# A change to a kernel

A Trainium2 kernel in raw Bass. Each change is traced through the code before it is run; then its result is given, and at the end why.

## The inputs

From the reference program:

~~~python
kernel_name = 'mk_xattn_ffn_d1_seqx_r2_4e2d91'
~~~

The reference program's inputs, by name, type and shape:

~~~text
x: float32 [8, 512, 2048]
ctx_4096: float32 [8, 512, 2048]
L0_xattn_Wt: float32 [512, 512]
L0_xattn_Wp: float32 [512, 512]
L0_xattn_Wg: float32 [512, 512]
L0_xattn_Wz: float32 [512, 64]
L0_xattn_gn_w: float32 [512]
L0_xattn_gn_b: float32 [512]
L0_ffn_up: float32 [16, 128, 512]
L0_ffn_down: float32 [16, 512, 128]
L0_ffn_perm: int32 [2048]
~~~

## The kernel

This version passes the check below. Parts that the changes do not touch are left out, as marked.

~~~python
from collections import Counter, defaultdict
from contextlib import ExitStack
import concourse.bass as bass
from concourse import mybir
F32 = mybir.dt.float32
F32R = mybir.dt.float32r
I32 = mybir.dt.int32
U32 = mybir.dt.uint32
ALU = mybir.AluOpType
ACT = mybir.ActivationFunctionType
AXIS = mybir.AxisListType
B = 8
C = 512
D = 2048
P = 128
NT = C // P
W = 512
NQ = D // W
ND = D // P
NM = 4
EPS = 1e-5
NRAW = 3
NFB = 6
TURN = [(15.9, 19.0, 22.3, 25.5)] + [(10.2, 15.0, 19.6, 24.2)] * 6
SBT = 5
UPS = (0, 2, 3)
S_EARLY = ([(-1 + 0.2 * dt, 0.5 + 0.2 * dt) for dt in range(4)],
           [(2.0, 2.5), (2.25, 2.75), (3.0, 3.25), (3.5, 3.75)])
S_LOAD = (-7.5, -6, -4.5, -2.8, -1, 3.2, 4.8, 6.8)
S_LATE = {4: 2.55, 5: 2.8, 6: 3.3, 7: 4.4}
def units(i):
    if i == 0:
        return []
    half = [8 * (i % 2) + h for h in range(8)]
    if i == 1:
        return [(h, [0]) for h in half]
    ws = [(h, [i - 2, i - 1]) for h in half]
    if i == B - 1:
# ... lines 39 to 41 left out
        ws += [(h, [i]) for h in range(ND) if h not in other[4:]]
    return ws
class Counts:
    def __init__(self):
        self.n = Counter()
        self.at = {}
    def up(self, signal, *key, sem=None, by=1):
        sem = sem or signal
        assert (signal, *key) not in self.at, (signal, key)
        self.n[sem] += by
        self.at[(signal, *key)] = (sem, self.n[sem])
        return (sem, self.n[sem])
    def dma(self, signal, *key, sem=None, count=1):
        return self.up(signal, *key, sem=sem, by=16 * count)
def plan():
    n = Counts()
    at, order, free, slot = n.at, [], {}, {}
# ... lines 59 to 61 left out
    def put(t, stage, *a):
        tasks.append((t, len(tasks), stage, a))
    def take(*buffers):
        return [t for k in buffers for t in held.pop(k, [])]
    def give(token, *buffers):
        for k in buffers:
            held[k].append(token)
    def ring(what, size):
        k = nxt[what] % size
        nxt[what] += 1
        return k
    def banks(k):
        return ("PP", k, 0), ("PP", k, 1)
    def parts(i):
        return (1, 2) if i == 0 or i % 2 else (2, 1)
    def s_half(i, dt):
        k = (dt + 2 * (i == 1)) % 4
        return ("R", 0 if k < 2 else parts(i)[0], k % 2)
    def y_unit(i, q):
        u, v = parts(i)
        return u if q % 2 else v
    def load_s(i, j):
        k = slot["s", i, j] = ring("raw", NRAW)
        free["s", i, j] = take(("raw", k))
        n.dma("s", i, j, sem=f"raw{k}", count=2)
        order.append(("load_s", i, j))
    def s_hi(i, dt):
        free["shi", i, dt] = take(s_half(i, dt))
        slot["half", i, dt] = s_half(i, dt)[1:]
        give(n.up("shi", i, dt), ("raw", slot["s", i, dt // 2]))
        order.append(("s_hi", i, dt))
    def s_lo(i, dt):
        give(n.up("slo", i, dt), ("raw", slot["s", i, dt // 2]))
        order.append(("s_lo", i, dt))
    def s_mm(i, dt, c1):
        if dt == 0:
            free["sb", i, c1] = take(("PP", c1 // 2, c1 % 2))
        t = n.up("smm", i, dt, c1)
        if c1 == NT - 1:
            give(t, s_half(i, dt))
        order.append(("s_mm", i, dt, c1))
    def load_x(i, ct):
        free["x", i, ct] = take(("X", ct))
        n.dma("x", i, ct, sem=f"xin{ct}")
        order.append(("load_x", i, ct))
    def bn_x(i, ct, q):
        n.up("bn1", i, ct, q)
        order.append(("bn_x", i, ct, q))
    def aggr_x(i):
        for ct in range(NT):
            n.up("mv1", i, ct)
        free["nmu", i] = take(("nmu",))
        n.up("nmu", i)
        order.append(("aggr_x", i))
    def root_x(i):
        free["rs1", i] = take(("rs1",))
        n.up("ve1", i)
        n.up("rs1", i)
        order.append(("root_x", i))
    def load_c(i, q):
        k = slot["c", i, q] = ring("raw", NRAW)
        free["c", i, q] = take(("raw", k))
        n.dma("c", i, q, sem=f"raw{k}")
        order.append(("load_c", i, q))
    def y_hi(i, q):
        u = slot["y", i, q] = y_unit(i, q)
        free["yhi", i, q] = take(("R", u, 0), ("R", u, 1))
        give(n.up("yhi", i, q), ("raw", slot["c", i, q]))
        order.append(("y_hi", i, q))
    def y_lo(i, q):
        give(n.up("ylo", i, q), ("raw", slot["c", i, q]))
        order.append(("y_lo", i, q))
    def add_c(i, q, ct):
        give(n.up("xc", i, q, ct), ("raw", slot["c", i, q]))
        order.append(("add_c", i, q, ct))
    def sum_c(i):
        free["scol", i] = take(("scol",))
        n.up("sst", i, 0)
        n.up("sst", i, 1)
        order.append(("sum_c", i))
    def store_sum(i):
        give(n.dma("vs", i), ("scol",))
        order.append(("store_sum", i))
    def spread_sum(i):
        free["sb", i] = take(("FB", SBT))
        n.dma("sb", i, sem="sbt")
        order.append(("spread_sum", i))
    def s_fix(i, c1):
        t = n.up("sfix", i, c1)
        if c1 == NT - 1:
            give(t, ("FB", SBT), ("nmu",))
        order.append(("s_fix", i, c1))
    def s_evh(i, c1):
        if c1 == 0:
            free["sev", i] = take(("R", 0, 0), ("R", 0, 1))
        t = n.up("sevh", i, c1)
        give(t, ("PP", c1 // 2, c1 % 2))
        order.append(("s_evh", i, c1))
    def s_evl(i, c1):
        t = n.up("sevl", i, c1)
        give(t, ("PP", c1 // 2, c1 % 2))
        if c1 == NT - 1:
            give(t, ("rs1",))
        order.append(("s_evl", i, c1))
    def y_mm(i, q, ot):
        free["y", i, q, ot] = take(("PP", 2 + ot // 2, ot % 2))
        t = n.up("ymm", i, q, ot)
        if ot == NT - 1:
            give(t, ("R", slot["y", i, q], 0), ("R", slot["y", i, q], 1))
        order.append(("y_mm", i, q, ot))
    def y_ev(i, q, pr):
        free["z", i, q, pr] = take(("Z", q, 2 * pr), ("Z", q, 2 * pr + 1))
        give(n.up("yev", i, q, pr), *banks(2 + pr))
        order.append(("y_ev", i, q, pr))
    def bn_y(i, q, ot):
        n.up("bny", i, q, ot)
        order.append(("bn_y", i, q, ot))
    def aggr_y(i):
        free["mvy", i] = take(("mvy",))
        for ot in range(NT + 1):
            n.up("mvy", i, ot)
        order.append(("aggr_y", i))
    def load_wph(i):
        free["wphl", i] = take(("HX",))
        n.dma("wphl", i)
        order.append(("load_wph", i))
    def load_wpl(i):
        u = parts(i)[1]
        free["wpll", i] = take(("R", u, 0), ("R", u, 1))
        n.dma("wpll", i)
        order.append(("load_wpl", i))
    def load_wg(i):
        k = slot["wg", i] = ring("raw", NRAW)
        free["wg", i] = take(("raw", k))
        n.dma("wg", i, sem=f"raw{k}")
        order.append(("load_wg", i))
    def v_mm(i, ot):
        free["v", i, ot] = take(("PP", ot // 2, ot % 2))
        t = n.up("vmm", i, ot)
        if ot == NT - 1:
            u = parts(i)[1]
            give(t, ("HX",), ("R", 0, 0), ("R", 0, 1))
            give(t, *([("R", u, 0), ("R", u, 1)] if i else [("G", 0), ("G", 1)]))
        order.append(("v_mm", i, ot))
    def v_att(i, ot):
        if ot == 0:
            free["att", i] = take(("att",))
        t = n.up("att", i, ot)
        give(t, ("PP", ot // 2, ot % 2))
        if ot == NT - 1:
            give(t, ("raw", slot["wg", i]))
        order.append(("v_att", i, ot))
    def g_bank(i):
        return (3, 1) if i == 0 else (1, 1)
    def g_mean_mm(i):
        free["gm", i] = take(("PP", *g_bank(i)))
        give(n.up("gmm", i, 0), ("att",))
        order.append(("g_mean_mm", i))
    def g_mean(i):
        for what in ("gm", "diff", "square", "sum", "att"):
            t = n.up("gst", i, what)
        order.append(("g_mean", i))
    def g_var_mm(i):
        n.up("gmm", i, 1)
        order.append(("g_var_mm", i))
    def g_var_a(i):
        give(n.up("gst", i, "va"), ("PP", *g_bank(i)))
        n.up("gst", i, "vaa")
        order.append(("g_var_a", i))
    def g_root(i):
        n.up("gpw", i, 0)
        n.up("gpw", i, 1)
        order.append(("g_root", i))
    def g_var_b(i):
        free["A", i] = take(("A",))
        free["bc", i] = take(("bc",))
        for what in ("r", "A", "mA", "bc"):
            n.up("gst", i, what)
        order.append(("g_var_b", i))
    def mean_x1(i):
        free["nm1", i] = take(("nm1",))
        t = [n.up("nm1", i, k) for k in range(2)]
        give(t[0], ("mvy",))
        give(t[1], ("scol",))
        order.append(("mean_x1", i))
    def x1_piece(i, ct, hf):
        t = n.up("x1", i, ct, hf)
        give(t, ("X", ct))
        if (ct, hf) == (NT - 1, 1):
            give(t, ("A",))
        order.append(("x1_piece", i, ct, hf))
    def square_x1(i, ct, hf):
        k = 2 * ct + hf
        if k == 0:
            free["sq", i] = take(("sq",))
        if i < B - 1:
            free["sqj", i, k] = take(*banks(2 + k % 2))
        t = n.up("sq", i, ct, hf)
        if i < B - 1:
            give(t, *banks(2 + k % 2))
        order.append(("square_x1", i, ct, hf))
    def sum_sq(i):
        free["vr", i] = take(("vr",))
        give(n.up("vr", i), ("sq",))
        order.append(("sum_sq", i))
    def root_x1(i):
        free["sd", i] = take(("sd",))
        for k in range(3):
            t = n.up("rs2", i, k)
            if k == 0:
                give(t, ("vr",))
        order.append(("root_x1", i))
    def shift_x1(i):
        free["nm2", i] = take(("nm2",))
        n.up("nm2", i)
        t = n.up("mb", i)
        give(t, ("bc",), ("nm1",))
        order.append(("shift_x1", i))
    def store_sd(i):
        give(n.dma("vq", i, count=8), ("sd",))
        order.append(("store_sd", i))
    def spread_sd(i):
        free["sm", i] = take(("SM", i % 2))
        n.dma("sdmb", i, sem=f"sdmb{i % 2}")
        order.append(("spread_sd", i))
    def xln2(i, ct):
        t = n.up("xln2", i, ct)
        if ct == NT - 1:
            give(t, ("nm2",))
        order.append(("xln2", i, ct))
    def turn(i, q, ct):
        if ct == 0:
            if i < B - 1:
                fb, sm = [("FB", k) for k in range(4)], [("SM", k) for k in range(2)]
                slot["tb", i, q] = sm if i == 0 and q % 2 else fb
            else:
                slot["tb", i, q] = [("raw", ring("raw", NRAW))]
            free["tb", i, q] = take(*slot["tb", i, q])
        t = n.up("tr", i, q, ct)
        give(t, ("Z", q, ct))
        order.append(("turn", i, q, ct))
    def store_x(i, q):
        give(n.dma("xg", i, q, sem=f"xg{q}", count=4), *slot["tb", i, q])
        order.append(("store_x", i, q))
    def raw_w(h):
        k = 2 * (h % 2) if h > 7 else 4
        return [("FB", k), ("FB", k + 1)]
    def load_raw(h):
        k = h % 2
        free["rw", h] = take(*raw_w(h))
        n.dma("rw", h, sem=f"rw{k}", count=2)
        order.append(("load_raw", h))
    def w_hi(h):
        k = h % 2
        free["wsp", h] = take(("WW", k, 0), ("WW", k, 1))
        give(n.up("whi", h), *raw_w(h))
        order.append(("w_hi", h))
    def w_lo(h):
        give(n.up("wlo", h), *raw_w(h))
        order.append(("w_lo", h))
    def keep_w(h):
        give(n.dma("wk", h, sem=f"wk{h % 2}"), ("WW", h % 2, 0), ("WW", h % 2, 1))
        order.append(("keep_w", h))
    def load_w(w, h, j):
        k = w % 2
        free["w", w, j] = take(("WW", k, j))
        n.dma("w", w, j, sem=f"w{k}{j}")
        order.append(("load_w", w, h, j))
    def gather(f, b, h):
        k = f % NFB
        free["g", f] = take(("FB", k))
        n.dma("g", f, sem=f"fb{k}")
        order.append(("gather", f, b, h))
    def g_hi(f, b):
        free["ghi", f] = take(("G", f % 2))
        n.up("ghi", f)
        order.append(("g_hi", f, b))
    def g_lo(f, b):
        n.up("glo", f)
        order.append(("g_lo", f, b))
    def resid(f, b):
        n.up("rmul", f)
        give(n.up("radd", f), ("SM", b % 2))
        order.append(("resid", f, b))
    def up_mm(f, p, k, w):
        slot["up", f, p] = k
        free["up", f, p] = take(*banks(k))
        t = n.up("up", f, p)
        give(t, ("WW", w % 2, 0))
        if p:
            give(t, ("G", f % 2))
        order.append(("up_mm", f, p, w))
    def gelu(f, p, kk, i):
        s = kk % 3
        buf = ("HX",) if s == 2 else ("R", parts(i)[0], s)
        slot["h", f, p] = buf
        free["h", f, p] = take(buf)
        n.up("hhi", f, p)
        n.up("gelu", f, p)
        order.append(("gelu", f, p))
    def h_lo(f, p):
        give(n.up("hlo", f, p), *banks(slot["up", f, p]))
        order.append(("h_lo", f, p))
    def dn_mm(f, p, w):
        if p == 0:
            free["dn", f] = take(("PP", 1, f % 2))
        t = n.up("dn", f, p)
        give(t, slot["h", f, p], ("WW", w % 2, 1))
        order.append(("dn_mm", f, p, w))
    def add_r(f):
        give(n.up("rr", f), ("PP", 1, f % 2))
        order.append(("add_r", f))
    def scatter(f, b, h):
        k = f % NFB
        give(n.dma("sc", f, sem=f"sc{k}"), ("FB", k))
        order.append(("scatter", f, b, h))
    def constants():
        n.up("half", 0)
        n.up("half", 1)
        for k in range(3):
            n.up("avg", k)
        n.up("bd0")
        order.append(("constants",))
    def load_setup():
        n.dma("wt")
        for g in range(2 * NT):
            n.dma("wz", g)
        for what in ("perm", "gw", "gb"):
            n.dma(what)
        order.append(("load_setup",))
    def load_wp():
        k = slot["wp"] = ring("raw", NRAW)
        free["wp"] = take(("raw", k))
        n.dma("wp", sem=f"raw{k}")
        order.append(("load_wp",))
    def wp_hi():
        give(n.up("wph"), ("raw", slot["wp"]))
        order.append(("wp_hi",))
    def wp_lo():
        give(n.up("wpl"), ("raw", slot["wp"]))
        order.append(("wp_lo",))
    def keep_wp():
        give(n.dma("wpk", count=2), ("HX",), ("G", 0), ("G", 1))
        order.append(("keep_wp",))
    def fold_mm():
        for pr in range(2):
            t = n.up("wc", pr)
        for q in range(NQ):
            for ct in range(NT):
                give(t, ("Z", q, ct))
        order.append(("fold_mm",))
    def fold_hi(pr):
        n.up("wch", pr)
        order.append(("fold_hi", pr))
    def fold_lo(pr):
        give(n.up("wcl", pr), *banks(2 + pr))
        order.append(("fold_lo", pr))
    put(-20, constants)
    put(-1.5, load_setup)
    put(5.2, load_wp)
    put(8.0, wp_hi)
    put(8.1, wp_lo)
    put(9.5, keep_wp)
    put(4.5, fold_mm)
    for pr in range(2):
        put(5.5 + 0.1 * pr, fold_hi, pr)
        put(5.7 + 0.1 * pr, fold_lo, pr)
    split = [(16 + 2 * k, h) for k, h in enumerate((10, 11, 12, 13, 14, 15, 8, 9))]
    split += [(88.3 + 2.9 * k, h) for k, h in enumerate((2, 3, 4, 5, 6, 7, 0, 1))]
    for t, h in split:
        put(t, load_raw, h)
        lag = 2.4 if h > 7 else 1.6
        put(t + lag, w_hi, h)
        put(t + lag + 0.2, w_lo, h)
        put(t + lag + 1.6, keep_w, h)
    base = [0, 36, 88] + [88 + 68 * k for k in range(1, B - 2)]
    f = 0
    w = 0
    w_used = {}
    kept = []
    for i in range(B):
        s0 = base[i]
        y0, v0, f0 = s0 + 16, s0 + 32, s0 + 36
        first = i == 0
        for j in range(8):
            put(s0 + (S_LOAD[j] if i > 1 else 0.3 if (i, j) == (1, 2) else 2 * j - (5 if i or j else 10)), load_s, i, j)
        for dt in range(ND):
            t = s0 + (dt - 2.6 if i < 2 else dt - 4.4 if dt < 4 else S_LATE.get(dt, dt - 2.6))
            put(t, s_hi, i, dt)
            put(t + 0.2, s_lo, i, dt)
            for c1 in range(NT):
                put(s0 + (dt + 0.25 * c1 if i < 2 or dt > 3 else S_EARLY[c1 // 2][dt][c1 % 2]), s_mm, i, dt, c1)
        for q in range(NQ):
            for ct in range(NT):
                t = s0 + 2.2 + 3.3 * ct + 0.8 * q if i == 2 else s0 + (4 * q + ct) * 0.85 + 0.9
                t = 11.9 + 1.2 * q + 0.29 * ct if first else s0 + 9.3 + 1.6 * ct + 0.4 * q if i == 1 else t
                put(t, bn_x, i, ct, q)
        if first:
            for ct in range(NT):
                put(3 + 2 * ct, load_x, i, ct)
        put(y0 + 2, aggr_x, i)
        put(y0 + 2.1, root_x, i)
        late = 1.0 if i == 1 else 0
        for q, t in enumerate((s0 + 9, s0 + 11, s0 + 13, y0 + 1.5 + late)):
            put(t, load_c, i, q)
        put(y0 + 2.5 + late, load_wg, i)
        for q, t in enumerate((y0 - 3, y0 + 0.4, y0 + 4.3, y0 + 8.3)):
            put(t, y_hi, i, q)
            put(t + 0.2, y_lo, i, q)
        for q, t in enumerate((y0 - 1, y0 + 1.2, y0 + 2.6, y0 + 4.6)):
            for ct in range(NT):
                put(t + 0.25 * ct + late, add_c, i, q, ct)
        put(y0 + 5.8 + late, sum_c, i)
        put(y0 + 5.9 + late, store_sum, i)
        put(y0 + 7.6 + late, spread_sum, i)
        for c1 in range(NT):
            put(y0 + 12.3 + 0.7 * c1, s_fix, i, c1)
            put(y0 + 12.5 + 0.7 * c1, s_evh, i, c1)
            put(y0 + 12.9 + 0.7 * c1, s_evl, i, c1)
        for q in range(NQ):
            for ot in range(NT):
                put(y0 + 4 * q + ot, y_mm, i, q, ot)
            for pr in range(2):
                t = y0 + 4 * q + 2 * pr + 2
                put(t, y_ev, i, q, pr)
                for e in range(2):
                    put(t + 0.6 + 0.5 * e, bn_y, i, q, 2 * pr + e)
        if i:
            put(y0 + 1, load_wph, i)
            put(y0 + 12.1, load_wpl, i)
        for ot in range(NT):
            put(v0 + ot + (0.5 if i and ot == NT - 1 else 0), v_mm, i, ot)
            put(v0 + ot + (1.4 if i and ot == NT - 1 else 0.95), v_att, i, ot)
        put(v0 + 3.4, aggr_y, i)
        put(f0 + 1.2, g_mean_mm, i)
        put(f0 + 1.25, g_mean, i)
        put(f0 + 2.3, g_var_mm, i)
        put(f0 + 2.35, g_var_a, i)
        put(f0 + 2.4, g_root, i)
        put(f0 + (3.9 if first else 4.97), g_var_b, i)
        last = i == B - 1
        for k in range(8):
            ct, hf = k // 2, k % 2
            t = f0 + 5 + 0.8 * k if first else f0 + 6.97 + (2 * (k // 2) + 0.02 * hf if i == 1 else 2 * k)
            put(t, x1_piece, i, ct, hf)
            put(t + 0.9 if first or last else base[i + 1] + 0.9 + 0.55 * k, square_x1, i, ct, hf)
            if hf and not last:
                put(base[2] + 3.3 * ct if i == 1 else t + 0.1, load_x, i + 1, ct)
        put(f0 + (4.1 if first else 5.1), mean_x1, i)
        e = f0 + 12 if first else f0 + 22.4 if last else base[i + 1] + 5.4
        put(e, sum_sq, i)
        put(e + 0.1, root_x1, i)
        put(e + 0.9, shift_x1, i)
        put(e + 1.2, store_sd, i)
        put(f0 + 33 if last else f0 + 29.5 if i == 0 else e + 5, spread_sd, i)
        for ct in range(NT):
            put(e + 1.1 + (0.6 if first else 0.9) * ct, xln2, i, ct)
        for q in range(NQ):
            t = base[i + 1] + TURN[i][q] if not last else e + 5.2 + 2 * q
            for ct in range(NT):
                put(t + 0.25 * ct, turn, i, q, ct)
            put(t + 1, store_x, i, q)
        ws = units(i)
        gs = [(b, h, x) for x, (h, bs) in enumerate(ws) for b in bs]
        end = len(gs)
        for g, (b, h, x) in enumerate(gs):
            lead = f0 + 2 * g
            put(max(lead - 4.85, v0 - 3 if g == 0 else v0 - 1), gather, f, b, h)
            put(lead - (2.3 if g else 3.0), g_hi, f, b)
            put(lead - (2.1 if g else 2.8), g_lo, f, b)
            put(lead - 0.8, resid, f, b)
            for p in range(2):
                kk = 2 * g + p
                left = 2 * end - kk
                tu = f0 + (kk - 1 if kk else -1)
                td = f0 + kk + 1.5
                if left < 3:
                    td = f0 + 2 * end + (-0.5 * left if last else (1.5, 0)[left - 1])
                put(tu, up_mm, f, p, UPS[(kk - 2 * end) % 3], w + x)
                put(tu + 0.6, gelu, f, p, kk, i)
                put(tu + 1.2, h_lo, f, p)
                put(td, dn_mm, f, p, w + x)
                w_used[w + x] = (tu + 0.55, td + 0.55)
            put(td + 0.45, add_r, f)
            put(td + 0.6, scatter, f, b, h)
            f += 1
        for x, (h, bs) in enumerate(ws):
            for j in range(2):
                if x < 2 and i < 3:
                    kept.append((w + x, j, h))
                    continue
                t = w_used[w + x - 2][j]
                t = max(t, y0 + 7 + 2 * x) if x < 2 else t
                put(t, load_w, w + x, h, j)
        w += len(ws)
    for t, _, stage, a in sorted(tasks, key=lambda t: t[:2]):
        stage(*a)
    for x, j, h in kept:
        at["w", x, j] = at["wlo", h]
    return order, at, free, slot, n.n
class Passed:
    def __init__(self, engine, sems):
        self.engine, self.sems, self.seen = engine, sems, {}
    def wait_ge(self, sem, value):
        if self.seen.get(sem, 0) < value:
            self.seen[sem] = value
            self.engine.wait_ge(self.sems[sem], value)
def build(nc, *args):
    with ExitStack() as ctx:
        build_in(nc, ctx, *args)
def build_in(nc, ctx, x, cx, xT, cT, Wt, WpT, Wg, WzT, gnw, gnb, up, down, perm, outs):
    def sb(name, shape, dt=F32):
        return ctx.enter_context(nc.sbuf_tensor(name, shape, dt))
    def f32(ap):
        return ap.bitcast(F32)
    order, at, free, slot, total = plan()
    S = {name: ctx.enter_context(nc.semaphore("s_" + name)) for name in total}
    PP = [ctx.enter_context(nc.psum_tensor(f"PP{k}", [P, 2, 512], F32)) for k in range(4)]
    X = sb("X", [P, NT, D])
    Z = sb("Z", [P, NT, D])
    R = [sb(f"R{k}", [P, 8, 512], F32R) for k in range(3)]
    HX = sb("HX", [P, 4, 512], F32R)
    RAW = [sb(f"RAW{k}", [P, 4, 512]) for k in range(NRAW)]
    WC = sb("WC", [P, 2, NT, C], F32R)
    WW = [sb(f"WW{k}", [P, 4, 512], F32R) for k in range(2)]
    GG = sb("GG", [P, 4, 512], F32R)
    G = [GG[:, 2 * k:2 * k + 2, :] for k in range(2)]
    FB = sb("FB", [P, NFB, 512])
    SMM = sb("SMM", [P, 4, 512])
    SM = [SMM[:, 2 * k:2 * k + 2, :] for k in range(2)]
    avg = sb("avg", [P, P])
    perm_sb = sb("perm_sb", [P, ND], I32)
    gw = sb("gw", [P, NT])
    gb = sb("gb", [P, NT])
    half = sb("half", [P, 2, NT])
    bn1 = sb("bn1", [P, NT, NQ * 6])
    bny = sb("bny", [P, NT, NQ * 6])
    mv1 = sb("mv1", [P, NT, 2])
    mvy = sb("mvy", [P, NT, 2])
    sq = sb("sq", [P, NT, 2])
    vr = sb("vr", [P, NT])
    nm1 = sb("nm1", [P, 2, NT])
    ve = sb("ve", [P, 3, NT])
    rs = sb("rs", [P, 3, NT])
    nmu = sb("nmu", [P, NT])
    nm2 = sb("nm2", [P, NT])
    sxc = sb("sxc", [P, NT, NQ])
    scol = sb("scol", [P, 2, NT])
    sd = sb("sd", [P, 2, NT])
    am = sb("am", [P, 2, NT])
    gm = sb("gm", [P, 2, NT])
    sm = sb("sm", [P, 6, NT])
    bc = sb("bc", [P, NT])
    xg_d = [nc.dram_tensor(f"xg_scratch{b}", [D, C], F32, kind="Internal") for b in range(B)]
    w_d = nc.dram_tensor("w_scratch", [ND, P, 4, 512], F32, kind="Internal")
    wp_d = nc.dram_tensor("wp_scratch", [P, 8, 512], F32, kind="Internal")
    vs_d = nc.dram_tensor("vs_scratch", [B, C], F32, kind="Internal")
    vq_d = nc.dram_tensor("vq_scratch", [B, 2, C], F32, kind="Internal")
    def cols(k):
        return slice(k * W, (k + 1) * W)
    def part(k):
        return slice(k * P, (k + 1) * P)
    def raw_tile(h):
        k = 2 * (h % 2) if h > 7 else 4
        return FB[:, k:k + 2, :]
    def s_bank(c1):
        return PP[c1 // 2][:, c1 % 2, :]
    def s_tile(i, dt, lo):
        u, h = slot["half", i, dt]
        return R[u][:, 4 * h + 2 * lo:4 * h + 2 * lo + 2, :]
    def s_raw(i, dt):
        return RAW[slot["s", i, dt // 2]][:].rearrange("p (w t) c -> p w t c", w=2)[:, :, dt % 2, :]
    def h_tile(f, p, lo):
        name, *k = slot["h", f, p]
        if name == "HX":
            return HX[:, 2 * lo:2 * lo + 2, :]
        return R[k[0]][:, 4 * k[1] + 2 * lo:4 * k[1] + 2 * lo + 2, :]
    def wpl_unit(i):
        return R[2 if i % 2 else 1] if i else GG
    def g_bank(i):
        return PP[3][:, 1, :] if i == 0 else PP[1][:, 1, :]
    def tb_tile(i, q):
        name, k = slot["tb", i, q][0]
        t = FB[:, 0:4, :] if name == "FB" else SMM[:] if name == "SM" else RAW[k][:]
        return t.rearrange("p a n -> p (a n)").rearrange("p (b c r) -> p b c r", b=16, c=4)
    def perm_of(h):
        return bass.IndirectOffsetOnAxis(ap=perm_sb[:, h:h + 1].bitcast(U32), axis=0)
    def tensor(eng):
        pe = Passed(eng, S)
        for stage, *a in order:
            if stage == "fold_mm":
                pe.wait_ge(*at["wt",])
                pe.wait_ge(*at["wz", 7])
                for ct in range(NT):
                    for ot in range(NT):
                        t = eng.matmul(PP[2 + ct // 2][:, ct % 2, part(ot)], Z[:, ot, part(ct)],
                                       Z[:, 0, 1024 + ot * P:1024 + (ot + 1) * P], start=True, stop=True)
                    if ct % 2:
                        t.then_inc(S["wc"], 1)
            elif stage == "s_mm":
                i, dt, c1 = a
                pe.wait_ge(*at["shi", i, dt])
                pe.wait_ge(*at["slo", i, dt])
                xh, ch = s_tile(i, dt, 0)[:, 0, :], s_tile(i, dt, 0)[:, 1, :]
                xl, cl = s_tile(i, dt, 1)[:, 0, :], s_tile(i, dt, 1)[:, 1, :]
                if dt == 0:
                    for t in free["sb", i, c1]:
                        pe.wait_ge(*t)
                for j, (l, r) in enumerate(((xl, ch), (xh, cl), (xh, ch))):
                    t = eng.matmul(s_bank(c1), l[:, part(c1)], r, start=(dt == 0 and j == 0),
                                   stop=(dt == ND - 1 and j == 2))
                t.then_inc(S["smm"], 1)
            elif stage == "y_mm":
# ... lines 675 to 682 left out
                for ct in range(NT):
                    for j, (l, r) in enumerate(((1, 0), (0, 4), (0, 0))):
                        t = eng.matmul(PP[2 + ot // 2][:, ot % 2, :], WC[:, l, ct, part(ot)], u[:, r + ct, :],
                                       start=(ct == 0 and j == 0), stop=(ct == NT - 1 and j == 2))
                t.then_inc(S["ymm"], 1)
            elif stage == "v_mm":
# ... lines 689 to 695 left out
                for c1 in range(NT):
                    for j, (l, r) in enumerate(((wpl_unit(i), 0), (HX, 4), (HX, 0))):
                        t = eng.matmul(s_bank(ot), l[:, c1, part(ot)], R[0][:, r + c1, :],
                                       start=(c1 == 0 and j == 0), stop=(c1 == NT - 1 and j == 2))
# ... lines 700 to 713 left out
            elif stage == "up_mm":
# ... lines 715 to 721 left out
                for e in range(2):
                    for j, (l, r) in enumerate(((1, 0), (0, 1), (0, 0))):
                        t = eng.matmul(PP[slot["up", f, p]][:, e, :], wt[:, l, part(2 * p + e)], g[:, r, :],
                                       start=(j == 0), stop=(j == 2))
                t.then_inc(S["up"], 1)
            elif stage == "dn_mm":
# ... lines 728 to 735 left out
                for e in range(2):
                    mt = 2 * p + e
                    for j, (l, r) in enumerate(((3, 0), (2, 1), (2, 0))):
                        t = eng.matmul(PP[1][:, f % 2, :], wt[:, l, part(mt)], h_tile(f, p, r)[:, e, :],
                                       start=(mt == 0 and j == 0), stop=(mt == NM - 1 and j == 2))
                t.then_inc(S["dn"], 1)
    def scalar(eng):
        act = Passed(eng, S)
        for stage, *a in order:
# ... lines 745 to 748 left out
            elif stage == "wp_hi":
                act.wait_ge(*at["wp",])
                eng.copy(HX[:], RAW[slot["wp"]][:]).then_inc(S["wph"], 1)
            elif stage == "w_hi":
                h = a[0]
                act.wait_ge(*at["rw", h])
                for t in free["wsp", h]:
                    act.wait_ge(*t)
                eng.copy(WW[h % 2][:, 0:4:2, :], raw_tile(h)).then_inc(S["whi"], 1)
            elif stage == "s_hi":
                i, dt = a
# ... lines 760 to 763 left out
            elif stage == "y_hi":
                i, q = a
                act.wait_ge(*at["c", i, q])
                for t in free["yhi", i, q]:
                    act.wait_ge(*t)
                eng.copy(R[slot["y", i, q]][:, 0:4, :], RAW[slot["c", i, q]][:]).then_inc(S["yhi"], 1)
            elif stage == "y_ev":
                i, q, pr = a
# ... lines 772 to 774 left out
                eng.copy(Z[:, 2 * pr:2 * pr + 2, cols(q)], PP[2 + pr][:]).then_inc(S["yev"], 1)
            elif stage == "s_evh":
                i, c1 = a
                act.wait_ge(*at["sfix", i, c1])
# ... lines 779 to 808 left out
            elif stage == "g_hi":
                f, b = a
                act.wait_ge(*at["g", f])
                for t in free["ghi", f]:
                    act.wait_ge(*t)
                eng.copy(G[f % 2][:, 0, :], FB[:, f % NFB, :]).then_inc(S["ghi"], 1)
            elif stage == "gelu":
                f, p = a
# ... lines 817 to 822 left out
    def vector(eng):
        dve = Passed(eng, S)
        for stage, *a in order:
# ... lines 826 to 858 left out
            elif stage == "y_lo":
                i, q = a
                dve.wait_ge(*at["yhi", i, q])
                u = R[slot["y", i, q]]
                eng.tensor_tensor(u[:, 4:8, :], RAW[slot["c", i, q]][:], f32(u[:, 0:4, :]),
                                  ALU.subtract).then_inc(S["ylo"], 1)
            elif stage == "add_c":
# ... lines 866 to 868 left out
                eng.tensor_tensor_reduce(out=X[:, ct, cols(q)], in0=X[:, ct, cols(q)],
                                         in1=RAW[slot["c", i, q]][:, ct, :], scale=1.0, scalar=0.0, op0=ALU.add,
                                         op1=ALU.add, accum_out=sxc[:, ct, q:q + 1]).then_inc(S["xc"], 1)
            elif stage == "sum_c":
# ... lines 873 to 879 left out
                eng.scalar_tensor_tensor(out=scol[:, 1, :], in0=mv1[:, :, 0], scalar=-float(D), in1=scol[:, 0, :],
                                         op0=ALU.mult, op1=ALU.add).then_inc(S["sst"], 1)
            elif stage == "s_fix":
                i, c1 = a
                dve.wait_ge(*at["smm", i, ND - 1, c1])
                dve.wait_ge(*at["sb", i])
                dve.wait_ge(*at["nmu", i])
                bank = s_bank(c1).rearrange("p (t n) -> p t n", t=NT)
                eng.scalar_tensor_tensor(out=bank, in0=FB[:, SBT, :].rearrange("p (n t) -> p t n", t=NT),
                                         scalar=nmu[:, c1:c1 + 1], in1=bank, op0=ALU.mult,
                                         op1=ALU.add).then_inc(S["sfix"], 1)
            elif stage == "s_evl":
                i, c1 = a
                dve.wait_ge(*at["sevh", i, c1])
# ... lines 894 to 911 left out
            elif stage == "v_att":
                i, ot = a
                dve.wait_ge(*at["vmm", i, ot])
                dve.wait_ge(*at["wg", i])
                if ot == 0:
                    for t in free["att", i]:
                        dve.wait_ge(*t)
                eng.tensor_tensor_reduce(out=s_bank(ot), in0=s_bank(ot), in1=RAW[slot["wg", i]][:, ot, :], scale=1.0,
                                         scalar=0.0, op0=ALU.mult, op1=ALU.add,
                                         accum_out=am[:, 0, ot:ot + 1]).then_inc(S["att"], 1)
# ... lines 922 to 1000 left out
            elif stage == "g_lo":
                f, b = a
                dve.wait_ge(*at["ghi", f])
                eng.tensor_tensor(G[f % 2][:, 1, :], FB[:, f % NFB, :], f32(G[f % 2][:, 0, :]),
                                  ALU.subtract).then_inc(S["glo"], 1)
            elif stage == "h_lo":
                f, p = a
                dve.wait_ge(*at["gelu", f, p])
                eng.tensor_tensor(h_tile(f, p, 1), PP[slot["up", f, p]][:], f32(h_tile(f, p, 0)),
                                  ALU.subtract).then_inc(S["hlo"], 1)
            elif stage == "add_r":
                f = a[0]
                dve.wait_ge(*at["dn", f, 1])
                dve.wait_ge(*at["radd", f])
                eng.tensor_tensor(FB[:, f % NFB, :], PP[1][:, f % 2, :], FB[:, f % NFB, :],
                                  ALU.add).then_inc(S["rr"], 1)
    def gpsimd(eng):
        pool = Passed(eng, S)
        for stage, *a in order:
            if stage == "wp_lo":
                pool.wait_ge(*at["wph",])
                eng.tensor_tensor(GG[:], RAW[slot["wp"]][:], f32(HX[:]), ALU.subtract).then_inc(S["wpl"], 1)
            elif stage == "w_lo":
                h = a[0]
                k = h % 2
                pool.wait_ge(*at["whi", h])
                eng.tensor_tensor(WW[k][:, 1:4:2, :], raw_tile(h), f32(WW[k][:, 0:4:2, :]),
                                  ALU.subtract).then_inc(S["wlo"], 1)
            elif stage == "root_x":
# ... lines 1030 to 1048 left out
            elif stage == "g_root":
# ... lines 1050 to 1053 left out
                eng.tensor_tensor(rs[:, 2, :], ve[:, 2, :], half[:, 0, :], ALU.pow).then_inc(S["gpw"], 1)
            elif stage == "gather":
                f, b, h = a
                for t in free["g", f]:
# ... lines 1058 to 1060 left out
                pool.wait_ge(*at["perm",])
                eng.indirect_dma_start(out=FB[:, f % NFB, :], out_offset=None, in_=xg_d[b][:, :],
                                       in_offset=perm_of(h)).then_inc(S[f"fb{f % NFB}"], 16)
            elif stage == "store_x":
                i, q = a
                pool.wait_ge(*at["tr", i, q, NT - 1])
                for r in range(4):
                    eng.dma_start(
                        xg_d[i][cols(q), part(r)].rearrange("(b j) c -> j b c", j=32),
                        tb_tile(i, q)[32 * r:32 * r + 32].rearrange("j b c r -> j b (c r)")).then_inc(S[f"xg{q}"], 16)
            elif stage == "resid":
                f, b = a
                pool.wait_ge(*at["ghi", f])
                pool.wait_ge(*at["glo", f])
                pool.wait_ge(*at["sdmb", b])
                eng.tensor_tensor(FB[:, f % NFB, :], FB[:, f % NFB, :], SM[b % 2][:, 0, :],
                                  ALU.mult).then_inc(S["rmul"], 1)
                pool.wait_ge(*at["rmul", f])
                eng.tensor_tensor(FB[:, f % NFB, :], FB[:, f % NFB, :], SM[b % 2][:, 1, :],
                                  ALU.add).then_inc(S["radd"], 1)
            elif stage == "scatter":
                f, b, h = a
                pool.wait_ge(*at["rr", f])
                eng.indirect_dma_start(out=outs[b][:, :], out_offset=perm_of(h), in_=FB[:, f % NFB, :],
                                       in_offset=None).then_inc(S[f"sc{f % NFB}"], 16)
    def sync(eng):
        sp = Passed(eng, S)
        for stage, *a in order:
            if stage == "load_setup":
                eng.dma_start(Z[:, :, 0:C], Wt.rearrange("(t p) c -> p t c", p=P)).then_inc(S["wt"], 16)
                sp.wait_ge(*at["bd0",])
                for g in range(2 * NT):
                    r = 64 * (g % 2)
                    eng.dma_start(Z[r:r + 64, 0, 1024 + 64 * g:1088 + 64 * g], WzT[g]).then_inc(S["wz"], 16)
                eng.dma_start(perm_sb[:], perm).then_inc(S["perm"], 16)
                eng.dma_start(gw[:], gnw).then_inc(S["gw"], 16)
                eng.dma_start(gb[:], gnb).then_inc(S["gb"], 16)
            elif stage == "load_wp":
                for t in free["wp"]:
                    sp.wait_ge(*t)
                eng.dma_start(RAW[slot["wp"]][:], WpT.rearrange("(t p) o -> p t o", p=P)).then_inc(
                    S[f"raw{slot['wp']}"], 16)
            elif stage == "keep_wp":
                sp.wait_ge(*at["wph",])
                sp.wait_ge(*at["wpl",])
                eng.dma_start(wp_d[:, 0:4, :], f32(HX[:])).then_inc(S["wpk"], 16)
                eng.dma_start(wp_d[:, 4:8, :], f32(GG[:])).then_inc(S["wpk"], 16)
            elif stage == "load_raw":
                h = a[0]
                k = h % 2
                for t in free["rw", h]:
                    sp.wait_ge(*t)
                eng.dma_start(raw_tile(h)[:, 0, :], up[h]).then_inc(S[f"rw{k}"], 16)
                eng.dma_start(raw_tile(h)[:, 1, :].rearrange("p (t d) -> p t d", t=NM),
                              down[h].rearrange("(t p) d -> p t d", p=P)).then_inc(S[f"rw{k}"], 16)
            elif stage == "keep_w":
                h = a[0]
                sp.wait_ge(*at["whi", h])
                sp.wait_ge(*at["wlo", h])
                eng.dma_start(w_d[h], f32(WW[h % 2][:])).then_inc(S[f"wk{h % 2}"], 16)
            elif stage == "load_s":
                i, j = a
                k = slot["s", i, j]
                for t in free["s", i, j]:
                    sp.wait_ge(*t)
                rows = slice(256 * j, 256 * (j + 1))
                eng.dma_start(RAW[k][:, 0:2, :], xT[i, rows, :].rearrange("(p t) c -> p t c", t=2)).then_inc(
                    S[f"raw{k}"], 16)
                eng.dma_start(RAW[k][:, 2:4, :], cT[i, rows, :].rearrange("(p t) c -> p t c", t=2)).then_inc(
                    S[f"raw{k}"], 16)
            elif stage == "load_x":
                i, ct = a
                for t in free["x", i, ct]:
                    sp.wait_ge(*t)
                eng.dma_start(X[:, ct, :], x[i, part(ct), :]).then_inc(S[f"xin{ct}"], 16)
            elif stage == "load_c":
                i, q = a
                k = slot["c", i, q]
                for t in free["c", i, q]:
                    sp.wait_ge(*t)
                eng.dma_start(RAW[k][:], cx[i, :, cols(q)].rearrange("(t p) d -> p t d", p=P)).then_inc(
                    S[f"raw{k}"], 16)
            elif stage == "load_wg":
                k = slot["wg", a[0]]
                for t in free["wg", a[0]]:
                    sp.wait_ge(*t)
                eng.dma_start(RAW[k][:], Wg.rearrange("(t p) o -> p t o", p=P)).then_inc(S[f"raw{k}"], 16)
            elif stage == "load_wph":
                for t in free["wphl", a[0]]:
                    sp.wait_ge(*t)
                sp.wait_ge(*at["wpk",])
                eng.dma_start(f32(HX[:]), wp_d[:, 0:4, :]).then_inc(S["wphl"], 16)
            elif stage == "load_wpl":
                for t in free["wpll", a[0]]:
                    sp.wait_ge(*t)
# ... lines 1156 to 1168 left out
            elif stage == "spread_sum":
                i = a[0]
                sp.wait_ge(*at["vs", i])
                for t in free["sb", i]:
                    sp.wait_ge(*t)
                eng.dma_start(FB[:, SBT, :], vs_d[i].partition_broadcast(P)).then_inc(S["sbt"], 16)
            elif stage == "store_sd":
                i = a[0]
# ... lines 1177 to 1201 left out
def kernel(x, ctx_4096, L0_xattn_Wt, L0_xattn_Wp, L0_xattn_Wg, L0_xattn_Wz, L0_xattn_gn_w, L0_xattn_gn_b,
# ... lines 1203 to 1206 left out
    ins = {
# ... lines 1208 to 1210 left out
        "gnw": np.asarray(L0_xattn_gn_w).reshape(4, 128).T, "gnb": np.asarray(L0_xattn_gn_b).reshape(4, 128).T,
        "up": L0_ffn_up, "down": L0_ffn_down, "perm": np.asarray(L0_ffn_perm).reshape(16, 128).T,
    }
    nc = bacc.Bacc("TRN2", target_bir_lowering=False, num_devices=1)
    arrays, args = {}, []
    for name, a in ins.items():
        a = np.ascontiguousarray(a)
        arrays["in_" + name] = a
        args.append(nc.dram_tensor("in_" + name, a.shape, mybir.dt.from_np(a.dtype), kind="ExternalInput").ap())
    args.append([nc.dram_tensor(f"out_{b}", (2048, 512), F32, kind="ExternalOutput").ap() for b in range(8)])
# ... lines 1221 to 1223 left out
    out = out.reshape(8, 2048, 4, 4, 32).transpose(0, 3, 2, 4, 1)
    return np.ascontiguousarray(out.reshape(8, 512, 2048))
~~~

## The check

Each version is built for the chip and then run in the instruction-level simulator with its race detector on. The run must end, and the outputs must be finite and agree with the reference within bounds. A version can fail by a data race, a semaphore race, a deadlock, NaN or inf, wrong values, a read of memory that it has not written, or a refusal by the build. The simulator fills memory that was never written with NaN and refuses most reads of bytes that still belong to an earlier tile. The race detector takes semaphore waits and drains, with what follows from them, as order. Queue order serves between TensorE's matmuls and transposes, except in the row-tile case below; on another engine it does not order a compute instruction's write after an earlier compute instruction's read, whatever the distance. It also counts as data races, when nothing orders them, two engines on one PSUM bank and 32-partition quadrant, reads included; two matmuls from different row tiles of one tiling mode into one bank and quadrant; and two Pool instructions in which different Q7 cores both read or both write the same 16 partitions, the cores being counted from each operand's start partition. A wait on an engine's compute instruction covers its earlier compute instructions. Most reads of SBUF or PSUM bytes last written under another tensor's name are refused, padding included.

## Change 1, to the kernel above

~~~diff
--- before.py
+++ after.py
@@ -191,7 +191,7 @@
         n.dma("wpll", i)
         order.append(("load_wpl", i))
     def load_wg(i):
-        k = slot["wg", i] = ring("raw", NRAW)
+        k = slot["wg", i] = slot["c", i, 3] if i == 2 else ring("raw", NRAW)
         free["wg", i] = take(("raw", k))
         n.dma("wg", i, sem=f"raw{k}")
         order.append(("load_wg", i))
@@ -304,12 +304,14 @@
         give(n.dma("xg", i, q, sem=f"xg{q}", count=4), *slot["tb", i, q])
         order.append(("store_x", i, q))
     def raw_w(h):
-        k = 2 * (h % 2) if h > 7 else 4
-        return [("FB", k), ("FB", k + 1)]
+        if h > 7:
+            return [("FB", 2 * (h % 2)), ("FB", 2 * (h % 2) + 1)]
+        return [("raw", slot["c", 2, 2 - h // 2 % 2])]
     def load_raw(h):
-        k = h % 2
+        sem = f"rw{h % 2}" if h > 7 else f"rh{h}"
         free["rw", h] = take(*raw_w(h))
-        n.dma("rw", h, sem=f"rw{k}", count=2)
+        n.dma("rw", h, sem=sem, count=2)
+        slot["rw", h] = raw_w(h)[0], sem
         order.append(("load_raw", h))
     def w_hi(h):
         k = h % 2
@@ -426,14 +428,19 @@
     for pr in range(2):
         put(5.5 + 0.1 * pr, fold_hi, pr)
         put(5.7 + 0.1 * pr, fold_lo, pr)
-    split = [(16 + 2 * k, h) for k, h in enumerate((10, 11, 12, 13, 14, 15, 8, 9))]
-    split += [(88.3 + 2.9 * k, h) for k, h in enumerate((2, 3, 4, 5, 6, 7, 0, 1))]
-    for t, h in split:
+    for k, h in enumerate((10, 11, 12, 13, 14, 15, 8, 9)):
+        t = 13.5 + 2.3 * k
         put(t, load_raw, h)
-        lag = 2.4 if h > 7 else 1.6
-        put(t + lag, w_hi, h)
-        put(t + lag + 0.2, w_lo, h)
-        put(t + lag + 1.6, keep_w, h)
+        put(t + 3.3, w_hi, h)
+        put(t + 3.5, w_lo, h)
+        put(t + 4.9, keep_w, h)
+    for k, h in enumerate((2, 4, 6, 0)):
+        t = 104 + (2.5, 5.2, 8.9, 12.1)[k]
+        for e in range(2):
+            put(t, load_raw, h + e)
+            put(109.6 + 3.3 * k + 1.6 * e, w_hi, h + e)
+            put(109.8 + 3.3 * k + 1.6 * e, w_lo, h + e)
+            put(111.1 + 3.3 * k + 1.6 * e, keep_w, h + e)
     base = [0, 36, 88] + [88 + 68 * k for k in range(1, B - 2)]
     f = 0
     w = 0
@@ -464,7 +471,7 @@
         late = 1.0 if i == 1 else 0
         for q, t in enumerate((s0 + 9, s0 + 11, s0 + 13, y0 + 1.5 + late)):
             put(t, load_c, i, q)
-        put(y0 + 2.5 + late, load_wg, i)
+        put(y0 + (9 if i == 2 else 2.5 + late), load_wg, i)
         for q, t in enumerate((y0 - 3, y0 + 0.4, y0 + 4.3, y0 + 8.3)):
             put(t, y_hi, i, q)
             put(t + 0.2, y_lo, i, q)
@@ -475,9 +482,9 @@
         put(y0 + 5.9 + late, store_sum, i)
         put(y0 + 7.6 + late, spread_sum, i)
         for c1 in range(NT):
-            put(y0 + 12.3 + 0.7 * c1, s_fix, i, c1)
-            put(y0 + 12.5 + 0.7 * c1, s_evh, i, c1)
-            put(y0 + 12.9 + 0.7 * c1, s_evl, i, c1)
+            put(y0 + 11.9 + 0.7 * c1, s_fix, i, c1)
+            put(y0 + 12.1 + 0.7 * c1, s_evh, i, c1)
+            put(y0 + 12.5 + 0.7 * c1, s_evl, i, c1)
         for q in range(NQ):
             for ot in range(NT):
                 put(y0 + 4 * q + ot, y_mm, i, q, ot)
@@ -506,7 +513,7 @@
             put(t, x1_piece, i, ct, hf)
             put(t + 0.9 if first or last else base[i + 1] + 0.9 + 0.55 * k, square_x1, i, ct, hf)
             if hf and not last:
-                put(base[2] + 3.3 * ct if i == 1 else t + 0.1, load_x, i + 1, ct)
+                put(base[2] - 1.5 + 3.3 * ct if i == 1 else t + 0.1, load_x, i + 1, ct)
         put(f0 + (4.1 if first else 5.1), mean_x1, i)
         e = f0 + 12 if first else f0 + 22.4 if last else base[i + 1] + 5.4
         put(e, sum_sq, i)
@@ -526,10 +533,10 @@
         end = len(gs)
         for g, (b, h, x) in enumerate(gs):
             lead = f0 + 2 * g
-            put(max(lead - 4.85, v0 - 3 if g == 0 else v0 - 1), gather, f, b, h)
+            put(max(lead - 6, v0 - 3 if g == 0 else v0 - 1), gather, f, b, h)
             put(lead - (2.3 if g else 3.0), g_hi, f, b)
             put(lead - (2.1 if g else 2.8), g_lo, f, b)
-            put(lead - 0.8, resid, f, b)
+            put(lead - 1.5, resid, f, b)
             for p in range(2):
                 kk = 2 * g + p
                 left = 2 * end - kk
@@ -622,8 +629,8 @@
     def part(k):
         return slice(k * P, (k + 1) * P)
     def raw_tile(h):
-        k = 2 * (h % 2) if h > 7 else 4
-        return FB[:, k:k + 2, :]
+        name, k = slot["rw", h][0]
+        return FB[:, k:k + 2, :] if name == "FB" else RAW[k][:, 2 * (h % 2):2 * (h % 2) + 2, :]
     def s_bank(c1):
         return PP[c1 // 2][:, c1 % 2, :]
     def s_tile(i, dt, lo):
@@ -1110,9 +1117,9 @@
                 k = h % 2
                 for t in free["rw", h]:
                     sp.wait_ge(*t)
-                eng.dma_start(raw_tile(h)[:, 0, :], up[h]).then_inc(S[f"rw{k}"], 16)
+                eng.dma_start(raw_tile(h)[:, 0, :], up[h]).then_inc(S[slot["rw", h][1]], 16)
                 eng.dma_start(raw_tile(h)[:, 1, :].rearrange("p (t d) -> p t d", t=NM),
-                              down[h].rearrange("(t p) d -> p t d", p=P)).then_inc(S[f"rw{k}"], 16)
+                              down[h].rearrange("(t p) d -> p t d", p=P)).then_inc(S[slot["rw", h][1]], 16)
             elif stage == "keep_w":
                 h = a[0]
                 sp.wait_ge(*at["whi", h])
~~~

### Trace

1. Hunks in order.
   - `load_wg`: for i=2, the slot becomes `slot["c", 2, 3]` and the raw ring does not advance.
   - `raw_w`/`load_raw`: weights h<8 move from FB 4,5 to half of a RAW buffer, with a semaphore `rh{h}` each. `slot["rw", h]` is added.
   - Split times: the early eight start at 13.5 with step 2.3. The late eight go in pairs, loaded from 106.5.
   - `load_wg` time: y0+9 for i=2.
   - `s_fix`, `s_evh`, `s_evl`: 0.4 earlier.
   - `load_x` for batch 2: 1.5 earlier.
   - `gather`: lead-6. `resid`: lead-1.5.
   - `raw_tile` and the two `load_raw` DMAs: new view and semaphore names.

2. General rule of the plan. Tasks are sorted by time, and each engine walks `order`. A token from `take` was always given earlier in that order. Only waits through `at[...]` can point forward, and a `take` placed before the matching `give` can lose protection. Each moved stage is tested for both.

3. Which RAW buffers do the late weights use? `slot["c", 2, 2 - h // 2 % 2]` sends h=2,3 to the slot of c(2,1), h=4,5 to c(2,2), h=6,7 to c(2,1) and h=0,1 to c(2,2). The batch 2 `load_s` calls end at 94.8. `load_c` then runs at 97, 99, 101 and 105.5, so the slots are a, a+1, a+2, a. Thus c(2,3) and wg(2) lie in a, while the weights lie in a+1 and a+2. The slots are distinct, and their keys exist before 106.5.

4. Is a+1 still being read when h=2 loads at 106.5? The chunk's readers are `y_hi` at 104.4, `y_lo` at 104.6 and `add_c` at 105.2 to 105.95. Each gives to `("raw", slot["c", i, q])`, so `take` gets every token. For a+2 the load is at 109.2 and the readers are `y_hi` 108.3, `y_lo` 108.5 and `add_c` 106.6 to 107.35. Both are covered.

5. `load_raw(3)` takes an empty list, since h=2 popped the tokens. Is it unprotected? It follows `load_raw(2)` on the sync queue at the same time value. The earlier `sp.wait_ge(*t)` calls stop that sequencer before either DMA is issued. The two DMAs write `2 * (h % 2)` onward, rows 0:2 and 2:4, so they are disjoint.

6. Reuse of a+1 by h=6,7 at 112.9: h=2 is split at 109.6/109.8 and h=3 at 111.2/111.4, all earlier. Reuse of a+2 by h=0,1 at 116.1: h=5 ends at 114.7. Some of these times coincide: `w_hi(4)` and `load_raw(6)` are both near 112.9, but h=4 belongs to a+2, so no token crosses. Next comes `load_s(3,0)` at 148.5 into a+1, long after `w_lo(7)` at 118.0. `load_s(3,1)` takes a+2 after `w_lo(1)` at 121.3.

7. `load_wg(2)` at 113 into a: the tokens are `y_hi(2,3)` at 112.3, `y_lo` at 112.5 and `add_c` up to 109.35. Its reader `v_att` starts at 120.95, and its last token, at 124.4, precedes `load_s(3,2)` at 150 or later. The ring phase shifts by one afterwards. Every later slot comes from `slot`, so nothing fixed depends on it.

8. Semaphores. `rh{h}` gets one load of two DMAs, and `w_hi` waits `at["rw", h]`, value 32. The Trainium skill page on DMA engines says partial values prove nothing when DMAs share a semaphore. Here the wait is for the full sum of both, with no further increment. `rw0`/`rw1` now serve only h>7: load 12 at 18.1 follows `w_lo(10)` at 17.0, and load 9 at 29.6 follows `w_lo(15)` at 28.5. `raw{a}` carries c(2,3), then wg only after its consumption. `S` is made from `total`, so the eight names exist. The printed stages use on the order of a hundred names, below the 256 on the core, of which some are reserved.

9. WW buffers. Late `w_hi` for even h: 109.6, 112.9, 116.2, 119.5; `keep_w`: 111.1, 114.4, 117.7, 121.0. Odd: `w_hi` 111.2, 114.5, 117.8, 121.1; `keep_w` 112.7, 116.0, 119.3, 122.6. Each reuse follows the keep before it. Batch 1 units end near 90, so their tokens are present. The last pair, 0 and 1, stays in WW0 and WW1 for w=8, 9. `up_mm` at 123 follows `w_lo(0)` at 119.7. `load_w(10)` takes WW tokens that include `keep_w(0)`. The `load_w` emission and its wait on the stored copy are left out.
   Early eight: `w_hi` 16.8 + 2.3k and `keep_w` 18.4 + 2.3k; with two buffers the reuse is 4.6 later, so the keep comes first. FB 0 to 3 are free of `turn` until 51.9.

10. `s_fix` at y0+11.9 waits smm (by y0-0.25), sb (issued y0+7.6 or 8.6) and nmu (y0+2.1 at most): all earlier. `s_evh` 0.2 later takes R0 after the last `s_mm`. `s_evl` ends at y0+14.6, before `v_mm` at y0+16.

11. `load_x(2, ct)` at 86.5 + 3.3ct: `x1_piece(1, 3, 1)` is at about 85.0, and `("X", ct)` tokens come from both halves, so the take finds them. `bn_x` for batch 2 starts at 90.2, and at 100.1 for ct=3, loaded at 96.4. The x1 operands are left out; the tokens mark the last read.

12. `gather`: g=0 at v0-2 = y0+14, others at f0+2g-6. FB5 is released by `s_fix(i, 3)` also at y0+14.0. Can g=0 be FB5? First f per batch is 0, 8, 24, 40, 56, 72, 88, residues 0, 2, 0, 4, 2, 0, 4, so never 5. At residue 4, g=1 uses FB5 at v0, two later. FB reuse within a batch: the scatter of g-6 is at f0+2g-8.9, before f0+2g-6. `store_x` of the previous batch is at most base+26.5, before base+30.

13. Does any gather of batch 7 now precede `store_x(7, 3)` at f0+34.6 on the same gpsimd queue? That would block if the gather waits on the store. Lines 39 to 41 of `units` and the gather waits are left out. Batch 6 still owes half of its units, and `other[4:]` is excluded from the last list. That fits four single groups after the first 16, then pairs in the order [6, 7]. The first batch 7 gather is then g=21, at f0+36, after the store. With g=20 it would be f0+34, too early; the printed lines do not settle this fully.

14. `resid` at lead-1.5 follows `g_lo` at lead-2.1 and `spread_sd`: batch 0 at 65.5 against 70.5, batch 7 at f0+33 against about f0+40.5. Its earlier SM release only helps `spread_sd`.

15. `raw_tile` returns [128, 2, 512] for both cases, the shape of `WW[k][:, 0:4:2, :]`. ScalarE and Pool read SBUF only, and no new SBUF tensor is added.

16. Weighing: no fault is found in the printed lines. The riskiest new access is the weight DMA into the context chunk's RAW buffer, closed by `free["rw", h] = take(*raw_w(h))` with all readers' tokens given earlier. The residual doubt is step 13. The forecast is a pass.

Verdict before the run: it passes the check (chance of passing: 86 in 100).

### Result

The version passed the check. It also gave the right result on a Trainium2 chip.

## Why change 1 passed

A near version failed with a data race:

~~~text
RaceCondition: Single-core race (core 0)
WRITE(RAW1) without proper synchronization with prior op WRITE(RAW1) that updates s_raw1 to 336, but this WRITE only waited on s_raw1 >= 320. Both are SDMA packets (numbered per (queue, engine) ring, over the whole run, in the order their producers registered them): prior is packets on HWDGE queue of SP (qSPDynamicHW) engines 0,1,2,3,4,5,6,7,8,9,10,11,12,13,14,15 (#147 on engine 0); current is packets on HWDGE queue of SP (qSPDynamicHW) engines 0,1,2,3,4,5,6,7,8,9,10,11,12,13,14,15 (#150 on engine 0): same ring (engine 0), but no packet from #147 up to (not including) #150 carries DMB or WB, a [cut]
[cut]
~~~

From that version to this one:

~~~diff
--- before.py
+++ after.py
@@ -307,7 +307,7 @@
         if h > 7:
             return [("FB", 2 * (h % 2)), ("FB", 2 * (h % 2) + 1)]
-        return [("raw", slot["c", 2, 1 + h // 2 % 2])]
+        return [("raw", slot["c", 2, 2 - h // 2 % 2])]
     def load_raw(h):
-        sem = f"rw{h % 2}" if h > 7 else f"raw{raw_w(h)[0][1]}"
+        sem = f"rw{h % 2}" if h > 7 else f"rh{h}"
         free["rw", h] = take(*raw_w(h))
         n.dma("rw", h, sem=sem, count=2)
~~~

The riskiest point is overwriting a context chunk's RAW buffer with late weights. `take` returns only tokens given by tasks sorted earlier. `return [("raw", slot["c", 2, 2 - h // 2 % 2])]` sends h=2 to c(2,1), whose readers stand at 104.4, 104.6 and 105.2 to 105.95, all before the load at 106.5. It sends h=4, at 109.2, to c(2,2), whose last reader is `y_lo` at 108.5. Every reader's token is therefore there to be waited on.

The near version's `1 + h // 2 % 2` gave h=2 the buffer of c(2,2). Its readers at 106.6 and later had given nothing by 106.5, so `take` came back empty. The count fits: c(2,2) is ring use 37 counted from 0, RAW1, and the eight `load_s` and five other loads there add 256 + 80 = 336. The load before it, s(2,7), ends at 320. So the prior write is `load_c` of c(2,2) and the current one is likely the first DMA of `load_raw(2)`, which had no wait for 336. The rule comes from the code's `take` and from the message; the Trainium skill's DMA page likewise says that one queue does not order a DMA's write after an earlier DMA's write.

The separate `rh{h}` semaphore also keeps a pair's increments apart; that fault alone was not run.

The trace in hindsight. The forecast was right. Steps 3 and 4 decided it: the slot order a+1 then a+2, checked against reader times before 106.5 and 109.2, is exactly what the near version got wrong. Step 8 closed the semaphore sharing. Step 13 rested on the left-out lines of `units` and on unseen gather waits, and guessed where batch 7's own gathers begin; the pass settles that no deadlock follows. The left-out x1 operands in step 11 and the `load_w` emission in step 9 are likewise settled for the simulator by the pass.

To carry over. When a load is moved into a buffer freed by a time-sorted plan, compare its time with every reader of the old contents: a `take` placed before a reader's `give` yields no wait, and one queue does not order a DMA's write after an earlier DMA's write.
